# A change to a kernel

A Trainium2 kernel in Tile. Each change is traced through the code before it is run; then its result is given, and at the end why.

## The inputs

The reference program's inputs, by name, type and shape:

~~~text
L0_attn_inputs: float32 [8, 1024, 128]
L0_attn_ln_gamma: float32 [128]
L0_attn_ln_beta: float32 [128]
L0_attn_Wq: float32 [16, 16]
L0_attn_bq: float32 [16]
L0_attn_Wk: float32 [16, 16]
L0_attn_bk: float32 [16]
L0_attn_Wv: float32 [16, 16]
L0_attn_bv: float32 [16]
L0_attn_Wp: float32 [16, 16]
L0_attn_u_bias: float32 [8, 16]
L0_attn_v_bias: float32 [8, 16]
L0_attn_Wo: float32 [128, 128]
L0_attn_bo: float32 [128]
L0_ffn_Wr1: float32 [128, 64]
L0_ffn_br1: float32 [64]
L0_ffn_ln_scale: float32 [64]
L0_ffn_ln_bias: float32 [64]
L0_ffn_Wr2: float32 [64, 8]
L0_ffn_br2: float32 [8]
L0_ffn_W1: float32 [8, 128, 1024]
L0_ffn_b1: float32 [8, 1024]
L0_ffn_W2: float32 [8, 512, 128]
L0_ffn_b2: float32 [8, 128]
~~~

## The kernel

This version passes the check below. Parts that the changes do not touch are left out, as marked.

~~~python
import math
# ... lines 2 to 13 stand in the diff
PSUM = bass.MemoryType.PSUM
P = 128
NB, S, D = 8, 1024, 128
H, DH = 8, 16
HG = 4
NG = H // HG
NT = S // P
NTT = NB * NT
QB = 512
NQ = S // QB
TQ = QB // P
# ... lines 25 to 30 stand in the diff
C_SEL4, C_SELD, C_BM, C_ONE = 1280, 1284, 1288, 1296
C_END = 1297
def _constants():
    div = np.exp(np.arange(0, D, 2, dtype=np.float32) * np.float32(-math.log(10000.0) / D))
    w = div.astype(np.float64)
    cst = np.zeros((P, C_END))
    tab_c = np.ones((P, NG, S + 1))
    tab_s = np.zeros((P, NG, S + 1))
    tab_p = np.zeros((P, NG, S))
    pos = np.arange(S + 1, dtype=np.float64)
    for j in range(HG):
        r = 32 * j
        cst[r:r + DH, C_SEL4 + j] = 1.0
        cst[r + DH, C_SELD + j] = 1.0
        cst[r + DH:r + 32, C_ONE] = 1.0
    for h in range(H):
        g, j = divmod(h, HG)
        cst[DH * h:DH * h + DH, C_BM + h] = 1.0
        for d in range(DH):
            cst[DH * h + d, C_PPAD + 128 * g + 32 * j + d] = 1.0
        for f in range(DH // 2):
            wf = w[DH // 2 * h + f]
            a, b = DH * h + 2 * f, DH * h + 2 * f + 1
            ra, rb = 32 * j + DH + 2 * f, 32 * j + DH + 2 * f + 1
            for kind, delta in ((0, S - 1), (2, -1)):
                base = C_RPAD + 512 * g + 128 * kind
                c, s = math.cos(delta * wf), math.sin(delta * wf)
                cst[a, base + ra], cst[b, base + ra] = c, -s
                cst[a, base + rb], cst[b, base + rb] = s, c
                base += 128
                cst[a, base + rb], cst[b, base + rb] = c, -s
                cst[a, base + ra], cst[b, base + ra] = s, c
            tab_c[ra, g] = tab_c[rb, g] = np.cos(pos * wf)
            tab_s[ra, g] = np.sin(pos * wf)
            tab_s[rb, g] = -np.sin(pos * wf)
            tab_p[ra, g] = np.sin(pos[:S] * wf)
# ... lines 67 to 80 stand in the diff
    while live:
        for item in list(live):
            for _ in range(item[1]):
                try:
                    next(item[0])
                except StopIteration:
                    live.remove(item)
                    break
@with_exitstack
def kernel_body(ctx: ExitStack, tc: tile.TileContext, a: dict, out: bass.AP):
    nc = tc.nc
# ... lines 92 to 97 stand in the diff
    ident = keep.tile([P, P], F32, name="ident")
# ... lines 99 to 112 stand in the diff
    r1 = keep.tile([P, NTT], F32, name="r1")
    def rsqrt(pool, r, var, eps, tag):
        v = pool.tile([P, NTT], F32, name=f"rv_{tag}", tag="rs_v")
        nc.vector.tensor_scalar(v, var, float(eps), None, ALU.add)
        s = pool.tile([P, NTT], F32, name=f"rs_{tag}", tag="rs_s")
        nc.scalar.activation(s, v, AF.Sqrt)
        nc.vector.reciprocal(r, s)
        nc.vector.tensor_tensor(s, r, r, ALU.mult)
        nc.vector.tensor_tensor(s, s, v, ALU.mult)
        nc.vector.tensor_scalar(s, s, -0.5, 1.5, ALU.mult, ALU.add)
        nc.vector.tensor_tensor(r, r, s, ALU.mult)
    def moments(pool, mv, src, n):
        st = pool.tile([P, 6], F32, name=f"st_{n}", tag="bnst")
        nc.vector.bn_stats(st, src)
        nc.vector.bn_aggr(mv[:, n, :], st)
    def col(mv, k):
        return mv[:, :, k:k + 1].rearrange("p n o -> p (n o)")
    with ExitStack() as at:
        acst = at.enter_context(tc.tile_pool(name="acst", bufs=1))
        ps_sc = at.enter_context(tc.tile_pool(name="ps_sc", bufs=2, space=PSUM))
        ps_ms = at.enter_context(tc.tile_pool(name="ps_ms", bufs=3, space=PSUM))
        ps_av = at.enter_context(tc.tile_pool(name="ps_av", bufs=1, space=PSUM))
        def wide(name):
            return ps_sc.tile([P, 2, QB], F32, name=name, tag="sc")
        def bank(name):
            return ps_ms.tile([P, QB], F32, name=name, tag="ms")
        cst = acst.tile([P, C_END], F32, name="cst")
        nc.scalar.dma_start(cst, a["cst"])
        tabc = acst.tile([P, NG, S + 1], F32, name="tabc")
        tabs = acst.tile([P, NG, S + 1], F32, name="tabs")
        tabp = acst.tile([P, NG, S], F32, name="tabp")
        gb = acst.tile([P, 2], F32, name="gb")
        sel4 = cst[:, C_SEL4:C_SEL4 + HG]
        seld = cst[:, C_SELD:C_SELD + HG]
        onecol = cst[:, C_ONE:C_ONE + 1]
        identb = acst.tile([P, P], BF16, name="identb")
        make_identity(nc, identb)
        def mask(name, width, base, chan, step):
            m = acst.tile([P, width], BF16, name=name)
            nc.gpsimd.memset(m, 0.0)
            nc.gpsimd.affine_select(out=m, in_=m, compare_op=ALU.is_ge, fill=BIG, base=base,
                                    pattern=[[step, width]], channel_multiplier=chan)
            return m
        mu = mask("mu", P + 1, -2, -1, 1)
        ml = mask("ml", P, 0, 1, -1)
        wq_p = [acst.tile([P, HG, 32], F32, name=f"wq_p{g}") for g in range(NG)]
        wk_p = [acst.tile([P, HG, 32], F32, name=f"wk_p{g}") for g in range(NG)]
        wv_p = [acst.tile([P, HG, 32], F32, name=f"wv_p{g}") for g in range(NG)]
        wo_p = [acst.tile([P, D], F32, name=f"wo_p{g}") for g in range(NG)]
        wc = [acst.tile([P, 4, P], F32, name=f"wc{g}") for g in range(NG)]
        bias = [acst.tile([P, 6], F32, name=f"bias{g}") for g in range(NG)]
        bv_bc = acst.tile([P, HG, 32], F32, name="bv_bc")
        with tc.tile_pool(name="setup", bufs=1) as sp:
            small = sp.tile([DH, 4, DH], F32, name="small")
            for i, n in enumerate(("Wq", "Wk", "Wv", "Wp")):
                nc.scalar.dma_start(small[:, i, :], a[n])
            sb = sp.tile([DH, 3], F32, name="sb")
            for i, n in enumerate(("bq", "bk", "bv")):
                nc.scalar.dma_start(sb[:, i:i + 1], a[n].rearrange("(p o) -> p o", o=1))
            rep = sp.tile([DH, P], F32, name="rep")
            nc.scalar.dma_start(rep, a["rep"])
            uv = sp.tile([P, 2], F32, name="uv")
            for i, n in enumerate(("u_bias", "v_bias")):
                nc.scalar.dma_start(uv[:, i:i + 1], a[n].rearrange("h (d o) -> (h d) o", o=1))
            for i, n in enumerate(("ln_gamma", "ln_beta")):
                nc.scalar.dma_start(gb[:, i:i + 1], a[n].rearrange("(p o) -> p o", o=1))
            row = sp.tile([1, DH + DR + NE], F32, name="row")
            nc.scalar.dma_start(row[:, 0:DH], a["bv"].rearrange("(o p) -> o p", o=1))
            nc.scalar.dma_start(row[:, DH:DH + DR], a["br1"].rearrange("(o p) -> o p", o=1))
            nc.scalar.dma_start(row[:, DH + DR:], a["br2"].rearrange("(o p) -> o p", o=1))
            for g in range(NG):
                nc.vector.memset(wo_p[g], 0.0)
                for j in range(HG):
                    h = HG * g + j
                    nc.scalar.dma_start(wo_p[g][32 * j:32 * j + DH, :], a["Wo"][DH * h:DH * h + DH, :])
# ... lines 188 to 205 stand in the diff
            rp = sp.tile([P, 67], F32, name="rp")
            nc.vector.tensor_copy(rp, pr[:, 0:67])
            pb = bank("pb")
            nc.tensor.matmul(pb[:, 0:DH + DR + NE], lhsT=ones[0:1, :], rhs=row, start=True, stop=True)
            nc.vector.tensor_copy(rows_bc, pb[:, 0:DH + DR + NE])
            nc.vector.memset(bv_bc, 1.0)
            nc.vector.tensor_copy(bv_bc[:, :, 0:DH], rows_bc[:, 0:DH].unsqueeze(1).to_broadcast([P, HG, DH]))
            def blocks(dst, i, h0, n):
                nc.vector.tensor_tensor(
                    dst,
                    rp[:, DH * i:DH * i + DH].unsqueeze(1).to_broadcast([P, n, DH]),
                    cst[:, C_BM + h0:C_BM + h0 + n].unsqueeze(2).to_broadcast([P, n, DH]),
                    ALU.mult,
                )
            for g in range(NG):
                for i, t in ((0, wq_p[g]), (1, wk_p[g]), (2, wv_p[g])):
                    nc.vector.memset(t, 0.0)
                    blocks(t[:, :, 0:DH], i, HG * g, HG)
            wq_b = sp.tile([P, H, DH], F32, name="wq_b")
            blocks(wq_b, 0, 0, H)
            wp_b = sp.tile([P, H, DH], F32, name="wp_b")
            blocks(wp_b, 3, 0, H)
            pt = bank("pt")
            nc.tensor.transpose(pt[:, 0:P], wq_b.rearrange("p h d -> p (h d)"), ident)
            wqT = sp.tile([P, P], F32, name="wqT")
            nc.vector.tensor_copy(wqT, pt[:, 0:P])
            bcol = sp.tile([P, 2], F32, name="bcol")
            nc.vector.tensor_tensor(bcol, uv, rp[:, 64:65].to_broadcast([P, 2]), ALU.add)
            for g in range(NG):
                ppad = cst[:, C_PPAD + P * g:C_PPAD + P * g + P]
                pg = bank(f"pg{g}")
                nc.tensor.matmul(pg, lhsT=wp_b.rearrange("p h d -> p (h d)"),
                                 rhs=cst[:, C_RPAD + 512 * g:C_RPAD + 512 * g + 512], start=True, stop=True)
                gm = sp.tile([P, 4, P], F32, name=f"gm{g}")
                nc.vector.tensor_copy(gm.rearrange("p k c -> p (k c)"), pg)
                pm = bank(f"pm{g}")
                nc.tensor.matmul(pm, lhsT=wqT, rhs=gm.rearrange("p k c -> p (k c)"), start=True, stop=True)
                nc.vector.tensor_copy(wc[g].rearrange("p k c -> p (k c)"), pm)
                nc.vector.tensor_tensor(wc[g][:, 0, :], wc[g][:, 0, :], wq_p[g].rearrange("p j c -> p (j c)"), ALU.add)
                pc = bank(f"pc{g}")
                for k in range(4):
                    nc.tensor.matmul(pc[:, k:k + 1], lhsT=gm[:, k, :], rhs=bcol[:, 1:2], start=True, stop=(k % 2 == 1))
                    if k % 2 == 0:
                        nc.tensor.matmul(pc[:, k:k + 1], lhsT=ppad, rhs=bcol[:, 0:1], start=False, stop=True)
# ... lines 250 to 260 stand in the diff
            r1b = sp.tile([P, NTT], F32, name="r1b")
            rsqrt(sp, r1, col(mv1, 1), 1e-5, "a")
            nc.vector.tensor_tensor(var2, r1, r1, ALU.mult)
# ... lines 264 to 269 stand in the diff
        def normed(pool, b, mean, r, name):
            sl = slice(b * NT, (b + 1) * NT)
            t = pool.tile([P, NT, D], F32, name=name, tag="xn")
            nc.gpsimd.tensor_tensor(t, xall[:, sl, :], mean[:, sl].unsqueeze(2).to_broadcast([P, NT, D]), ALU.subtract)
            nc.gpsimd.tensor_tensor(t, t, r[:, sl].unsqueeze(2).to_broadcast([P, NT, D]), ALU.mult)
            return t
        def prepare(b):
            xn = normed(ap1, b, col(mv1, 0), r1, f"xn{b}")
            pt = wide(f"xt{b}")
            flat = pt.rearrange("p c q -> p (c q)")
            for n in range(NT):
                nc.tensor.transpose(flat[:, n * P:(n + 1) * P], xn[:, n, :], ident)
            xt = ap2.tile([P, S + 1], F32, name=f"xT{b}", tag="xT")
            nc.scalar.activation(xt[:, 0:S], flat, AF.Identity, bias=gb[:, 1:2], scale=gb[:, 0:1])
            nc.gpsimd.memset(xt[:, S:S + 1], 0.0)
            return xt
        def flat(t):
            return t.rearrange("p j c -> p (j c)")
        def spread(src, name):
            nb = ap1.tile([P, QB], F32, name=f"nb_{name}", tag="nb")
            nc.vector.tensor_copy(nb.rearrange("p (n x) -> p n x", x=32), src.unsqueeze(2).to_broadcast([P, TQ * HG, 32]))
            ps = bank(name)
            for n in range(TQ):
                nc.tensor.transpose(ps[:, n * P:(n + 1) * P], nb[:, n * P:(n + 1) * P], ident)
            return ps
        def project(b, g, xt, s):
            u = f"{b}_{g}"
            ql = ap2.tile([P, S], F32, name=f"ql{u}", tag="ql")
            qu = ap2.tile([P, S], F32, name=f"qu{u}", tag="qu")
            ka = ap2.tile([P, S], F32, name=f"ka{u}", tag="ka")
            vt = ap2.tile([P, S + 1], F32, name=f"vt{u}", tag="vt")
            va = ap2.tile([P, NT, P], F32, name=f"va{u}", tag="va")
            bd = ap2.tile([P, NT, HG], F32, name=f"bd{u}", tag="bd")
            s.update(ql=ql, qu=qu, ka=ka, vt=vt, va=va, bd=bd)
            bs = bias[g]
            for hf in range(NQ):
                c0 = hf * QB
                for up, dst in ((0, ql), (1, qu)):
                    k, o = 2 * up, c0 + up
                    pq = wide(f"pq{u}_{hf}_{up}")
                    if up:
                        nc.tensor.matmul(pq[:, 0, :], lhsT=flat(wq_p[g]), rhs=xt[:, c0:c0 + QB], start=True, stop=False)
                    nc.tensor.matmul(pq[:, 0, :], lhsT=wc[g][:, k, :], rhs=xt[:, o:o + QB], start=not up, stop=True)
                    nc.tensor.matmul(pq[:, 1, :], lhsT=wc[g][:, k + 1, :], rhs=xt[:, o:o + QB], start=True, stop=True)
                    t1 = ap1.tile([P, QB], F32, name=f"t1{u}_{hf}_{up}", tag="t1")
                    t2 = ap1.tile([P, QB], F32, name=f"t2{u}_{hf}_{up}", tag="t2")
                    nc.vector.scalar_tensor_tensor(t1, pq[:, 0, :], bs[:, k:k + 1], tabc[:, g, o:o + QB], ALU.add, ALU.mult)
                    nc.vector.scalar_tensor_tensor(t2, pq[:, 1, :], bs[:, k + 1:k + 2], tabs[:, g, o:o + QB], ALU.add, ALU.mult)
                    nc.gpsimd.tensor_tensor(dst[:, c0:c0 + QB], t1, t2, ALU.add)
                    yield
                pk = wide(f"pk{u}_{hf}")
                nc.tensor.matmul(pk[:, 0, :], lhsT=flat(wk_p[g]), rhs=xt[:, c0:c0 + QB], start=True, stop=True)
                nc.tensor.matmul(pk[:, 1, :], lhsT=flat(wv_p[g]), rhs=xt[:, c0:c0 + QB], start=True, stop=True)
                nc.vector.scalar_tensor_tensor(ka[:, c0:c0 + QB], pk[:, 0, :], bs[:, 4:5], tabp[:, g, c0:c0 + QB], ALU.add, ALU.add)
                nc.scalar.activation(vt[:, c0:c0 + QB], pk[:, 1, :], AF.Identity, bias=bs[:, 5:6])
                yield
            nc.gpsimd.memset(vt[:, S:S + 1], 0.0)
            pd = ap1.tile([P, S], F32, name=f"pd{u}", tag="pd")
            nc.gpsimd.tensor_tensor(pd[:, 0:S - 1], ql[:, 0:S - 1], ka[:, 1:S], ALU.mult)
            nc.gpsimd.memset(pd[:, S - 1:S], BIG)
            pv = wide(f"pv{u}").rearrange("p c (n x) -> p (c n) x", x=P)
            for n in range(NT):
                nc.tensor.matmul(pv[:, n, :], lhsT=xt[:, n * P:(n + 1) * P], rhs=flat(wv_p[g]), start=True, stop=True)
            nc.vector.tensor_tensor(va, pv, flat(bv_bc).unsqueeze(1).to_broadcast([P, NT, P]), ALU.add)
            yield
            pb_ = bank(f"pb{u}")
            for n in range(NT):
                nc.tensor.matmul(pb_[:, n * HG:(n + 1) * HG], lhsT=pd[:, n * P:(n + 1) * P], rhs=sel4, start=True, stop=True)
            nc.vector.tensor_copy(flat(bd), pb_[:, 0:NT * HG])
            yield
        def attend(b, g, s):
            u = f"{b}_{g}"
            ql, qu, ka, vt, va, bd = (s[k] for k in ("ql", "qu", "ka", "vt", "va", "bd"))
            neg = ap2.tile([P, NT, HG], F32, name=f"neg{u}", tag="neg")
            avs = {}
            def score(qt, j):
                r, qc = slice(32 * j, 32 * j + 32), slice(qt * P, qt * P + P)
                dg = bank(f"dg{u}_{qt}_{j}")[:, 0:P]
                t = wide(f"sc{u}_{qt}_{j}")
                above = []
                for c in range(NQ):
# ... lines 351 to 359 left out
                    if hi > lo:
                        above.append((c, lo, hi, k0 + lo - qt * P))
# ... lines 362 to 366 left out
                mx = ap3.tile([P, 3], F32, name=f"mx{u}_{qt}_{j}", tag="mx")
                nc.vector.tensor_reduce(mx[:, 0:1], dg, AX.X, ALU.max)
                nc.vector.tensor_reduce(mx[:, 1:2], tf, AX.X, ALU.max)
                nc.vector.tensor_copy(mx[:, 2:3], bd[:, qt, j:j + 1])
                nm = neg[:, qt, j:j + 1]
                nc.vector.tensor_reduce(nm, mx, AX.X, ALU.max, negate=True)
                et = ap3.tile([P, S], F32, name=f"et{u}_{qt}_{j}", tag="et")
                ed = ap3.tile([P, P], F32, name=f"ed{u}_{qt}_{j}", tag="ed")
                nc.scalar.activation(ed, dg, AF.Exp, bias=nm)
                nc.scalar.activation(et, tf, AF.Exp, bias=nm)
                nc.gpsimd.tensor_tensor(et[:, qc], et[:, qc], ed, ALU.add)
                return qt, j, et
            def turn(qt, j, et):
                eT = ap3.tile([P, NT, P], F32, name=f"eT{u}_{qt}_{j}", tag="eT")
                for c in range(NQ):
                    ps = bank(f"tp{u}_{qt}_{j}_{c}")
                    for n in range(TQ):
                        k = c * QB + n * P
                        nc.tensor.transpose(ps[:, n * P:(n + 1) * P], et[:, k:k + P], ident)
                    dst = eT[:, c * TQ:(c + 1) * TQ, :].rearrange("p n q -> p (n q)")
                    if c == 0:
                        nc.scalar.copy(dst, ps)
                    else:
                        nc.vector.tensor_copy(dst, ps)
                return qt, j, eT
            def weigh(qt, j, eT):
                q, n = divmod(qt, TQ)
                if (n, j) == (0, 0):
                    avs[q] = ps_av.tile([P, QB], F32, name=f"av{u}_{q}", tag="av")
                o = avs[q][32 * j:32 * j + 32, n * P:(n + 1) * P]
                for kt in range(NT):
                    nc.tensor.matmul(o, lhsT=va[:, kt, 32 * j:32 * j + 32], rhs=eT[:, kt, :],
                                     start=(kt == 0), stop=(kt == NT - 1))
                return q if (n, j) == (TQ - 1, HG - 1) else None
            def close(q):
                q0, t0 = q * QB, q * TQ
                eb = ap2.tile([P, TQ * HG], F32, name=f"eb{u}_{q}", tag="eb")
                nc.vector.tensor_tensor(eb, flat(bd[:, t0:t0 + TQ, :]), flat(neg[:, t0:t0 + TQ, :]), ALU.add)
                nc.scalar.activation(eb, eb, AF.Exp)
                ctxt = ap2.tile([P, QB], F32, name=f"cx{u}_{q}", tag="cx")
                nc.vector.tensor_tensor(ctxt, spread(eb, f"sb{u}_{q}"), vt[:, q0 + 1:q0 + 1 + QB], ALU.mult)
                nc.vector.tensor_tensor(ctxt, avs[q], ctxt, ALU.add)
                yield
                pn = bank(f"pn{u}_{q}")
                for n in range(TQ):
                    nc.tensor.matmul(pn[:, n * HG:(n + 1) * HG], lhsT=ctxt[:, n * P:(n + 1) * P], rhs=seld, start=True, stop=True)
                rd = ap2.tile([P, TQ * HG], F32, name=f"rd{u}_{q}", tag="rd")
                nc.vector.reciprocal(rd, pn[:, 0:TQ * HG])
                yield
                nc.vector.tensor_tensor(ctxt, ctxt, spread(rd, f"sr{u}_{q}"), ALU.mult)
                yield
                po = bank(f"po{u}_{q}").rearrange("p (n e) -> p n e", e=D)
                for n in range(TQ):
                    nc.tensor.matmul(po[:, n, :], lhsT=ctxt[:, n * P:(n + 1) * P], rhs=wo_p[g], start=True, stop=True)
                t0 = b * NT + q * TQ
                nc.vector.tensor_tensor(xall[:, t0:t0 + TQ, :], po, xall[:, t0:t0 + TQ, :], ALU.add)
                if g == NG - 1:
                    for n in range(t0, t0 + TQ):
                        moments(ap3, mv2, xall[:, n, :], n)
                yield
            scored, turned, closing = [], [], []
            steps = [(qt, j) for qt in range(NT) for j in range(HG)]
            for i in range(len(steps) + 3):
                if i < len(steps):
                    scored.append(score(*steps[i]))
                if i >= 3:
                    q = weigh(*turned.pop(0))
                    if q is not None:
                        closing.append(close(q))
                if 2 <= i < len(steps) + 2:
                    turned.append(turn(*scored.pop(0)))
                if closing and next(closing[0], 0) == 0:
                    closing.pop(0)
                yield
            for c in closing:
                for _ in c:
                    yield
        units = [(b, g) for b in range(NB) for g in range(NG)]
        xts = {0: prepare(0)}
        state = {n: {} for n in units}
        _interleave((project(0, 0, xts[0], state[0, 0]), 1))
        for i, (b, g) in enumerate(units):
            work = [(attend(b, g, state[b, g]), 4)]
            if i + 1 < len(units):
                nb_, ng = units[i + 1]
                if nb_ not in xts:
                    xts[nb_] = prepare(nb_)
# ... lines 454 to 485 stand in the diff
        rh = rk.tile([P, NTT], F32, name="rh")
        rsqrt(rk, rh, col(mvh, 1), 1e-6, "d")
        lg = rk.tile([P, NTT, NE], F32, name="lg")
        for b in range(NB):
            sl = slice(b * NT, (b + 1) * NT)
            hb = hs[:, sl, :]
            nc.gpsimd.tensor_tensor(hb, hb, col(mvh, 0)[:, sl].unsqueeze(2).to_broadcast([P, NT, DR]), ALU.subtract)
            nc.gpsimd.tensor_tensor(hb, hb, rh[:, sl].unsqueeze(2).to_broadcast([P, NT, DR]), ALU.mult)
            pt = ps_w.tile([P, S], F32, name=f"ht{b}", tag="w")
            for n in range(NT):
                nc.tensor.transpose(pt[0:DR, n * P:(n + 1) * P], hs[:, b * NT + n, :], ident)
            hT = r2p.tile([DR, S], F32, name=f"hT{b}", tag="hT")
            nc.scalar.activation(hT, pt[0:DR, :], AF.Gelu_apprx_tanh, bias=lns[:, 1:2], scale=lns[:, 0:1])
            pl = ps_n.tile([P, NT, NE], F32, name=f"pl{b}", tag="n")
            for n in range(NT):
                nc.tensor.matmul(pl[:, n, :], lhsT=hT[:, n * P:(n + 1) * P], rhs=wr2_sb, start=True, stop=True)
            nc.vector.tensor_tensor(lg[:, sl, :], pl, rows_bc[:, DH + DR:].unsqueeze(1).to_broadcast([P, NT, NE]), ALU.add)
        def over(t):
            return t.unsqueeze(2).to_broadcast([P, NTT, NE])
# ... lines 505 to 515 stand in the diff
        def first(sel, src, m):
            nc.vector.tensor_reduce(m, src, AX.X, ALU.max)
            nc.vector.tensor_tensor(tt, src, over(m), ALU.is_equal)
# ... lines 519 to 585 stand in the diff
    import concourse.bacc as bacc
# ... lines 587 to 592 stand in the diff
        arrays[f"in_{n}"] = v
        aps[n] = nc.dram_tensor(f"in_{n}", v.shape, mybir.dt.from_np(v.dtype), kind="ExternalInput").ap()
    out = nc.dram_tensor("out_0", (NB, S, D), F32, kind="ExternalOutput").ap()
    with tile.TileContext(nc) as tc:
        kernel_body(tc, aps, out)
    r = run_bass_kernel_spmd(nc, [arrays], core_ids=[0])
    return r.results[0]["out_0"]
~~~

## The check

Each version is built for the chip and then run in the instruction-level simulator with its race detector on. The run must end, and the outputs must be finite and agree with the reference within bounds. A version can fail by a data race, a semaphore race, a deadlock, NaN or inf, wrong values, a read of memory that it has not written, or a refusal by the build. The simulator fills memory that was never written with NaN and refuses most reads of bytes that still belong to an earlier tile. Tile gives a tile its slot at its first write; tiles of one tag take their slots in the order in which the code first writes them, while other ready work may be reordered; a deadlock over slots is found when the kernel is built.

## Change 1, to the kernel above

~~~diff
--- before.py
+++ after.py
@@ -2,12 +2,14 @@
 from contextlib import ExitStack
 import numpy as np
 import concourse.bass as bass
+import concourse.bass_types as bass_types
 import concourse.tile as tile
 from concourse import mybir
 from concourse.masks import make_identity
 from concourse._compat import with_exitstack
 F32 = mybir.dt.float32
 BF16 = mybir.dt.bfloat16
+I32 = mybir.dt.int32
 AF = mybir.ActivationFunctionType
 ALU = mybir.AluOpType
 AX = mybir.AxisListType
@@ -25,6 +27,13 @@
 NE, FF = 8, 512
 NFC = FF // P
 DR = 64
+BT = 256
+HB = BT // P
+NPAIR = 2 * NB * S
+NBLK = NPAIR // BT + NE - 1
+REG = NB * S
+XW = D + 2
+WW = 2 * FF + NFC * D + 2 * NFC + 1
 SCALE = 1.0 / math.sqrt(D)
 BIG = -1.0e30
 C_PPAD, C_RPAD = 0, 256
@@ -67,14 +76,11 @@
             tab_p[rb, g] = np.cos(pos[:S] * wf)
     tab_c *= SCALE
     tab_s *= SCALE
-    sel8 = np.zeros((NE, NE, P))
-    for e in range(NE):
-        sel8[e, e] = 1.0
     rep = np.zeros((DH, P))
     for h in range(H):
         rep[np.arange(DH), DH * h + np.arange(DH)] = 1.0
     rev = np.tile(NE - np.arange(NE), (P, 1))
-    out = {"cst": cst, "tab_c": tab_c, "tab_s": tab_s, "tab_p": tab_p, "sel8": sel8, "rep": rep, "rev": rev}
+    out = {"cst": cst, "tab_c": tab_c, "tab_s": tab_s, "tab_p": tab_p, "lt": np.triu(np.ones((P, P)), 1), "rep": rep, "rev": rev}
     return {k: np.ascontiguousarray(v, dtype=np.float32) for k, v in out.items()}
 def _interleave(*gens):
     live = list(gens)
@@ -92,6 +98,9 @@
     x_v = a["inputs"].rearrange("b (n p) e -> p (b n) e", p=P)
     out_v = out.rearrange("b (n p) e -> p (b n) e", p=P)
     keep = ctx.enter_context(tc.tile_pool(name="keep", bufs=1))
+    dram = ctx.enter_context(tc.tile_pool(name="dram", bufs=1, space=bass.MemoryType.DRAM))
+    xs = dram.tile([NE * REG + P, XW], F32, name="xs")
+    ys = dram.tile([NPAIR + P, D], F32, name="ys")
     xall = keep.tile([P, NTT, D], F32, name="xall")
     for b in range(NB):
         nc.sync.dma_start(xall[:, b * NT:(b + 1) * NT, :], x_v[:, b * NT:(b + 1) * NT, :])
@@ -99,14 +108,11 @@
     make_identity(nc, ident)
     ones = keep.tile([P, P], F32, name="ones")
     nc.gpsimd.memset(ones, 1.0)
-    w1_sb = keep.tile([P, NE, 2 * FF], F32, name="w1_sb")
     wr1_sb = keep.tile([P, DR], F32, name="wr1_sb")
     wr2_sb = keep.tile([DR, NE], F32, name="wr2_sb")
     lns = keep.tile([DR, 2], F32, name="lns")
-    sel8 = keep.tile([NE, NE, P], F32, name="sel8")
+    lt = keep.tile([P, P], F32, name="lt")
     rev = keep.tile([P, NE], F32, name="rev")
-    b1T = keep.tile([P, NE, 2 * NFC], F32, name="b1T")
-    b2T = keep.tile([P, NE], F32, name="b2T")
     rows_bc = keep.tile([P, DH + DR + NE], F32, name="rows_bc")
     mv1 = keep.tile([P, NTT, 2], F32, name="mv1")
     mv2 = keep.tile([P, NTT, 2], F32, name="mv2")
@@ -188,18 +194,12 @@
             nc.scalar.dma_start(wo_p[0][DH:DH + 1, :], a["bo"].rearrange("(o p) -> o p", o=1))
             for t, n in ((tabc, "tab_c"), (tabs, "tab_s"), (tabp, "tab_p")):
                 nc.scalar.dma_start(t, a[n])
-            b1r = sp.tile([NE * 2 * NFC, P], F32, name="b1r")
-            nc.gpsimd.dma_start(b1r, a["b1"].rearrange("e (c f) -> (e c) f", f=P))
-            b2r = sp.tile([NE, P], F32, name="b2r")
-            nc.gpsimd.dma_start(b2r, a["b2"])
             nc.gpsimd.dma_start(wr1_sb, a["Wr1"])
             nc.gpsimd.dma_start(wr2_sb, a["Wr2"])
             for i, n in enumerate(("ln_scale", "ln_bias")):
                 nc.gpsimd.dma_start(lns[:, i:i + 1], a[n].rearrange("(p o) -> p o", o=1))
-            nc.gpsimd.dma_start(sel8, a["sel8"])
+            nc.gpsimd.dma_start(lt, a["lt"])
             nc.gpsimd.dma_start(rev, a["rev"])
-            for e in range(NE):
-                nc.gpsimd.dma_start(w1_sb[:, e, :], a["W1"][e])
             pr = bank("pr")
             nc.tensor.matmul(pr[:, 0:64], lhsT=rep, rhs=small.rearrange("p w d -> p (w d)"), start=True, stop=True)
             nc.tensor.matmul(pr[:, 64:67], lhsT=rep, rhs=sb, start=True, stop=True)
@@ -250,11 +250,6 @@
                 nc.tensor.matmul(pc[:, 4:6], lhsT=ppad, rhs=rp[:, 65:67], start=True, stop=True)
                 nc.vector.tensor_copy(bias[g], pc[:, 0:6])
                 nc.vector.tensor_tensor(bias[g][:, 5:6], bias[g][:, 5:6], onecol, ALU.add)
-            pt1 = bank("pt1")
-            nc.tensor.transpose(pt1[:, 0:64], b1r, ident[0:64, 0:64])
-            nc.tensor.transpose(pt1[:, 64:64 + NE], b2r, ident[0:NE, 0:NE])
-            nc.vector.tensor_copy(b1T.rearrange("p e c -> p (e c)"), pt1[:, 0:64])
-            nc.vector.tensor_copy(b2T, pt1[:, 64:64 + NE])
             for n in range(NTT):
                 moments(sp, mv1, xall[:, n, :], n)
             var2 = sp.tile([P, NTT], F32, name="var2")
@@ -264,6 +259,10 @@
             nc.vector.tensor_tensor(var2, var2, col(mv1, 1), ALU.mult)
             rsqrt(sp, r1b, var2, 1e-5, "b")
             nc.vector.tensor_tensor(r1, r1, r1b, ALU.mult)
+        zero = acst.tile([P, 8 * XW], F32, name="zero")
+        nc.vector.memset(zero, 0.0)
+        for r0 in range(0, NE * REG, 8 * P):
+            nc.sync.dma_start(xs[r0:r0 + 8 * P, :].rearrange("(p r) x -> p (r x)", p=P), zero)
         ap1 = at.enter_context(tc.tile_pool(name="ap1", bufs=1))
         ap2 = at.enter_context(tc.tile_pool(name="ap2", bufs=2))
         ap3 = at.enter_context(tc.tile_pool(name="ap3", bufs=3))
@@ -454,32 +453,47 @@
                 work.append((project(nb_, ng, xts[nb_], state[nb_, ng]), 1))
             _interleave(*work)
     fp = ctx.enter_context(tc.tile_pool(name="fp", bufs=1))
-    w2_sb = fp.tile([P, NE, NFC, D], F32, name="w2_sb")
-    for e in range(NE):
-        nc.sync.dma_start(w2_sb[:, e, :, :], a["W2"][e].rearrange("(c f) d -> f c d", f=P))
-    xlT = fp.tile([P, NTT * P], F32, name="xlT")
-    maskT = fp.tile([NE, NTT * P], F32, name="maskT")
+    xs_v = bass_types.dram_disjoint_views(xs, 2 * NTT)
+    ys_v = bass_types.dram_disjoint_views(ys, NBLK * HB)
+    widx = fp.tile([P, NBLK], I32, name="widx")
+    xidx = fp.tile([P, NBLK, HB], I32, name="xidx")
     with ExitStack() as ro:
         rk = ro.enter_context(tc.tile_pool(name="rk", bufs=1))
         r2p = ro.enter_context(tc.tile_pool(name="r2p", bufs=2))
         ps_w = ro.enter_context(tc.tile_pool(name="ps_w", bufs=2, space=PSUM))
         ps_n = ro.enter_context(tc.tile_pool(name="ps_n", bufs=2, space=PSUM))
+        rows = rk.tile([P, NTT, 2, XW], F32, name="rows")
+        dsts = rk.tile([P, NTT, 2], I32, name="dsts")
+        nc.gpsimd.iota(dsts, pattern=[[P, NTT], [NB * S, 2]], base=0, channel_multiplier=1)
+        nc.vector.tensor_copy(rows[:, :, :, D + 1:XW].bitcast(I32), dsts.unsqueeze(3))
+        spare = rk.tile([P, XW], F32, name="spare")
+        nc.gpsimd.memset(spare, 0.0)
+        nc.gpsimd.iota(spare[:, D + 1:XW].bitcast(I32), pattern=[[0, 1]], base=NPAIR, channel_multiplier=1)
+        nc.sync.dma_start(xs[NE * REG:NE * REG + P, :], spare)
+        ltb = rk.tile([P, P], BF16, name="ltb")
+        nc.vector.tensor_copy(ltb, lt)
+        onesb = rk.tile([P, P], BF16, name="onesb")
+        nc.gpsimd.memset(onesb, 1.0)
+        offs = rk.tile([P, NE], F32, name="offs")
+        nc.gpsimd.iota(offs, pattern=[[REG, NE]], base=0, channel_multiplier=0, allow_small_or_imprecise_dtypes=True)
         r2 = rk.tile([P, NTT], F32, name="r2")
         rsqrt(rk, r2, col(mv2, 1), 1e-5, "c")
         hs = rk.tile([P, NTT, DR], F32, name="hs")
         mvh = rk.tile([P, NTT, 2], F32, name="mvh")
         for b in range(NB):
             sl = slice(b * NT, (b + 1) * NT)
-            xn = r2p.tile([P, NT, D], F32, name=f"yn{b}", tag="yn")
+            xn = rows[:, sl, 0, 0:D]
             nc.gpsimd.tensor_tensor(xn, xall[:, sl, :], col(mv2, 0)[:, sl].unsqueeze(2).to_broadcast([P, NT, D]), ALU.subtract)
             nc.gpsimd.tensor_tensor(xn, xn, r2[:, sl].unsqueeze(2).to_broadcast([P, NT, D]), ALU.mult)
+            nc.vector.tensor_copy(rows[:, sl, 1, 0:D], xn)
             pt = ps_w.tile([P, S], F32, name=f"yt{b}", tag="w")
             for n in range(NT):
-                nc.tensor.transpose(pt[:, n * P:(n + 1) * P], xn[:, n, :], ident)
-            nc.scalar.copy(xlT[:, b * S:(b + 1) * S], pt)
+                nc.tensor.transpose(pt[:, n * P:(n + 1) * P], rows[:, b * NT + n, 0, 0:D], ident)
+            xlT = r2p.tile([P, S], F32, name=f"xlT{b}", tag="xlT")
+            nc.scalar.copy(xlT, pt)
             ph = ps_n.tile([P, NT, DR], F32, name=f"ph{b}", tag="n")
             for n in range(NT):
-                nc.tensor.matmul(ph[:, n, :], lhsT=xlT[:, b * S + n * P:b * S + (n + 1) * P], rhs=wr1_sb, start=True, stop=True)
+                nc.tensor.matmul(ph[:, n, :], lhsT=xlT[:, n * P:(n + 1) * P], rhs=wr1_sb, start=True, stop=True)
             nc.vector.tensor_tensor(hs[:, sl, :], ph, rows_bc[:, DH:DH + DR].unsqueeze(1).to_broadcast([P, NT, DR]), ALU.add)
             for n in range(b * NT, (b + 1) * NT):
                 moments(r2p, mvh, hs[:, n, :], n)
@@ -505,11 +519,9 @@
         revb = rev.unsqueeze(1).to_broadcast([P, NTT, NE])
         ex = rk.tile([P, NTT, NE], F32, name="ex")
         tt = rk.tile([P, NTT, NE], F32, name="tt")
-        s1 = rk.tile([P, NTT, NE], F32, name="s1")
-        s2 = rk.tile([P, NTT, NE], F32, name="s2")
+        ss = [rk.tile([P, NTT, NE], F32, name=f"s{k}") for k in range(2)]
         top = rk.tile([P, NTT], F32, name="top")
-        m1 = rk.tile([P, NTT], F32, name="m1")
-        m2 = rk.tile([P, NTT], F32, name="m2")
+        ms = [rk.tile([P, NTT], F32, name=f"m{k}") for k in range(2)]
         nc.vector.tensor_reduce(top, lg, AX.X, ALU.max)
         nc.vector.tensor_tensor(lg, lg, over(top), ALU.subtract)
         nc.scalar.activation(ex, lg, AF.Exp)
@@ -519,67 +531,176 @@
             nc.vector.tensor_tensor(tt, tt, revb, ALU.mult)
             nc.vector.tensor_reduce(top, tt, AX.X, ALU.max)
             nc.vector.tensor_tensor(sel, tt, over(top), ALU.is_equal)
-        first(s1, ex, m1)
-        nc.vector.scalar_tensor_tensor(lg, s1, -4.0, ex, ALU.mult, ALU.add)
-        first(s2, lg, m2)
-        nc.vector.tensor_tensor(s1, s1, s2, ALU.add)
-        nc.vector.tensor_tensor(s1, s1, ex, ALU.mult)
-        nc.vector.tensor_tensor(m1, m1, m2, ALU.add)
-        nc.vector.reciprocal(m2, m1)
-        nc.vector.tensor_tensor(s1, s1, over(m2), ALU.mult)
+        first(ss[0], ex, ms[0])
+        nc.vector.scalar_tensor_tensor(lg, ss[0], -4.0, ex, ALU.mult, ALU.add)
+        first(ss[1], lg, ms[1])
+        sel = rk.tile([P, NTT + 1, NE], BF16, name="sel")
+        nc.vector.tensor_tensor(sel[:, 0:NTT, :], ss[0], ss[1], ALU.add)
+        nc.vector.memset(sel[:, NTT:NTT + 1, :], 0.0)
+        nc.vector.tensor_tensor(top, ms[0], ms[1], ALU.add)
+        nc.vector.reciprocal(top, top)
+        for k in range(2):
+            nc.vector.tensor_tensor(rows[:, :, k, D:D + 1], ms[k].unsqueeze(2), top.unsqueeze(2), ALU.mult)
+        slot = rk.tile([P, NTT, 2], I32, name="slot")
         for b in range(NB):
-            pt = ps_w.tile([P, S], F32, name=f"mt{b}", tag="w")
+            b0 = b * NT
+            pr = ps_n.tile([P, NT + 1, NE], F32, name=f"rank{b}", tag="n")
+            nc.tensor.matmul(pr[:, 0:NT, :], lhsT=ltb, rhs=sel[:, b0:b0 + NT, :], start=True, stop=False)
+            nc.tensor.matmul(pr[:, NT, :], lhsT=ltb, rhs=sel[:, NTT, :], start=False, stop=False)
             for n in range(NT):
-                nc.tensor.transpose(pt[0:NE, n * P:(n + 1) * P], s1[:, b * NT + n, :], ident)
-            nc.vector.tensor_copy(maskT[:, b * S:(b + 1) * S], pt[0:NE, :])
+                nc.tensor.matmul(pr[:, n + 1:NT + 1, :], lhsT=onesb,
+                                 rhs=sel[:, b0 + n:b0 + n + 1, :].to_broadcast([P, NT - n, NE]),
+                                 start=False, stop=(n == NT - 1))
+            pos = r2p.tile([P, NT + 1, NE], F32, name=f"pos{b}", tag="pos")
+            nc.vector.tensor_tensor(pos, pr, offs.unsqueeze(1).to_broadcast([P, NT + 1, NE]), ALU.add)
+            nc.vector.tensor_copy(offs, pos[:, NT, :])
+            for k in range(2):
+                at_ = r2p.tile([P, NT, NE], F32, name=f"at{b}_{k}", tag="at")
+                nc.vector.tensor_tensor(at_, pos[:, 0:NT, :], ss[k][:, b0:b0 + NT, :], ALU.mult)
+                af = r2p.tile([P, NT], F32, name=f"af{b}_{k}", tag="af")
+                nc.vector.tensor_reduce(af, at_, AX.X, ALU.add)
+                nc.vector.tensor_copy(slot[:, b0:b0 + NT, k], af)
+            for n in range(b0, b0 + NT):
+                for k in range(2):
+                    nc.gpsimd.indirect_dma_start(
+                        xs_v[2 * n + k], bass.IndirectOffsetOnAxis(ap=slot[:, n, k:k + 1], axis=0),
+                        rows[:, n, k, :], None)
+        def tab(pattern, name, base=0, chan=0):
+            t = rk.tile([P] + [c for _, c in pattern], F32, name=name)
+            nc.gpsimd.iota(t, pattern=pattern, base=base, channel_multiplier=chan, allow_small_or_imprecise_dtypes=True)
+            return t
+        KB = REG // BT
+        steps = tab([[0, NE], [BT, KB]], "steps")
+        eid = tab([[REG, NE]], "eid")
+        inrow = tab([[0, NBLK], [P, HB]], "inrow", 0, 1)
+        part = tab([[1, 1]], "part", 0, 1)
+        bi = tab([[1, NBLK], [0, NE]], "bi")
+        ee = tab([[0, NBLK], [1, NE]], "ee")
+        cnt = rk.tile([P, NE], F32, name="cnt")
+        nc.vector.tensor_tensor(cnt, offs, eid, ALU.subtract)
+        tk = rk.tile([P, NE, KB], F32, name="tk")
+        nc.vector.tensor_tensor(tk, cnt.unsqueeze(2).to_broadcast([P, NE, KB]), steps, ALU.is_gt)
+        nblk = rk.tile([P, NE], F32, name="nblk")
+        nc.vector.tensor_reduce(nblk, tk, AX.X, ALU.add)
+        ends = rk.tile([P, NE], F32, name="ends")
+        nc.vector.tensor_copy(ends[:, 0:1], nblk[:, 0:1])
+        for e in range(1, NE):
+            nc.vector.tensor_tensor(ends[:, e:e + 1], ends[:, e - 1:e], nblk[:, e:e + 1], ALU.add)
+        done = rk.tile([P, NBLK, NE], F32, name="done")
+        tmp = rk.tile([P, NBLK, NE], F32, name="tmp")
+        eb_ = rk.tile([P, NBLK], F32, name="eb_")
+        kb = rk.tile([P, NBLK], F32, name="kb")
+        cb = rk.tile([P, NBLK], F32, name="cb")
+        def wide_(t):
+            return t.unsqueeze(1).to_broadcast([P, NBLK, NE])
+        nc.vector.tensor_tensor(done, wide_(ends), bi, ALU.is_le)
+        nc.vector.tensor_reduce(eb_, done, AX.X, ALU.add)
+        nc.vector.tensor_tensor(done, done, wide_(nblk), ALU.mult)
+        nc.vector.tensor_reduce(kb, done, AX.X, ALU.add)
+        nc.vector.tensor_tensor(kb, bi[:, :, 0], kb, ALU.subtract)
+        nc.vector.tensor_tensor(tmp, eb_.unsqueeze(2).to_broadcast([P, NBLK, NE]), ee, ALU.is_equal)
+        nc.vector.tensor_tensor(tmp, tmp, wide_(cnt), ALU.mult)
+        nc.vector.tensor_reduce(cb, tmp, AX.X, ALU.add)
+        nc.vector.tensor_scalar(kb, kb, float(BT), None, ALU.mult)
+        rel = rk.tile([P, NBLK, HB], F32, name="rel")
+        ok = rk.tile([P, NBLK, HB], F32, name="ok")
+        def halves(t):
+            return t.unsqueeze(2).to_broadcast([P, NBLK, HB])
+        nc.vector.tensor_tensor(rel, inrow, halves(kb), ALU.add)
+        nc.vector.tensor_tensor(ok, rel, halves(cb), ALU.is_lt)
+        nc.vector.tensor_scalar(cb, eb_, float(REG), part, ALU.mult, ALU.subtract)
+        nc.vector.tensor_tensor(rel, rel, halves(cb), ALU.add)
+        nc.vector.tensor_scalar(rel, rel, float(-NE * REG), None, ALU.add)
+        nc.vector.tensor_tensor(rel, rel, ok, ALU.mult)
+        nc.vector.tensor_scalar(rel, rel, part, float(NE * REG), ALU.add, ALU.add)
+        nc.vector.tensor_copy(xidx, rel)
+        nc.vector.tensor_scalar(eb_, eb_, float(NE - 1), float(P), ALU.min, ALU.mult)
+        nc.vector.tensor_scalar(widx, eb_, part, None, ALU.add)
+    wp = ctx.enter_context(tc.tile_pool(name="wp", bufs=3))
     f2 = ctx.enter_context(tc.tile_pool(name="f2", bufs=2))
     f3 = ctx.enter_context(tc.tile_pool(name="f3", bufs=3))
     ps_h = ctx.enter_context(tc.tile_pool(name="ps_h", bufs=4, space=PSUM))
+    ps_x = ctx.enter_context(tc.tile_pool(name="ps_x", bufs=1, space=PSUM))
     ps_y = ctx.enter_context(tc.tile_pool(name="ps_y", bufs=2, space=PSUM))
-    ps_m = ctx.enter_context(tc.tile_pool(name="ps_m", bufs=2, space=PSUM))
-    TB = 512
-    NTB = NTT * P // TB
-    accs = {}
-    def finish(t, e, gt):
-        mb = ps_m.tile([P, TB], F32, name=f"mb{t}_{e}", tag="m")
-        nc.tensor.matmul(mb, lhsT=sel8[:, e, :], rhs=maskT[:, t * TB:(t + 1) * TB], start=True, stop=True)
-        ms = f2.tile([P, TB], F32, name=f"ms{t}_{e}", tag="ms")
-        nc.scalar.copy(ms, mb)
-        y = ps_y.tile([P, TB], F32, name=f"y{t}_{e}", tag="y")
+    ps_t = ctx.enter_context(tc.tile_pool(name="ps_t", bufs=1, space=PSUM))
+    def fetch(i):
+        wb = wp.tile([P, WW], F32, name=f"wb{i}", tag="wb")
+        nc.gpsimd.indirect_dma_start(wb, None, a["wx"], bass.IndirectOffsetOnAxis(ap=widx[:, i:i + 1], axis=0))
+        xb = wp.tile([P, HB, XW], F32, name=f"xb{i}", tag="xb")
+        for k in range(HB):
+            nc.gpsimd.indirect_dma_start(xb[:, k, :], None, xs, bass.IndirectOffsetOnAxis(ap=xidx[:, i, k:k + 1], axis=0))
+        return wb, xb
+    def turn_in(i, xb):
+        pt = ps_x.tile([P, BT], F32, name=f"xp{i}", tag="x")
+        for k in range(HB):
+            nc.tensor.transpose(pt[:, k * P:(k + 1) * P], xb[:, k, 0:D], ident)
+        xt = f2.tile([P, BT], F32, name=f"xt{i}", tag="xt")
+        nc.vector.tensor_copy(xt, pt)
+        return xt
+    W2_0, B1_0 = 2 * FF, 2 * FF + NFC * D
+    B2_0 = B1_0 + 2 * NFC
+    def hidden(i, wb, xt):
+        gt = f2.tile([P, NFC, BT], F32, name=f"gt{i}", tag="gt")
         for c in range(NFC):
-            nc.tensor.matmul(y, lhsT=w2_sb[:, e, c, :], rhs=gt[:, c, :], start=(c == 0), stop=(c == NFC - 1))
-        if e == 0:
-            accs[t] = f2.tile([P, TB], F32, name=f"acc{t}", tag="acc")
-            nc.vector.scalar_tensor_tensor(accs[t], y, b2T[:, e:e + 1], ms, ALU.add, ALU.mult)
-        else:
-            ty = f2.tile([P, TB], F32, name=f"ty{t}_{e}", tag="ty")
-            nc.vector.scalar_tensor_tensor(ty, y, b2T[:, e:e + 1], ms, ALU.add, ALU.mult)
-            nc.gpsimd.tensor_tensor(accs[t], accs[t], ty, ALU.add)
-        if e == NE - 1:
-            po = ps_m.tile([P, TB], F32, name=f"fo{t}", tag="m")
-            for n in range(TB // P):
-                nc.tensor.transpose(po[:, n * P:(n + 1) * P], accs[t][:, n * P:(n + 1) * P], ident)
-            ot = f2.tile([P, TB // P, D], F32, name=f"ot{t}", tag="ot")
-            sl = slice(t * (TB // P), (t + 1) * (TB // P))
-            nc.vector.tensor_tensor(ot, po.rearrange("p (n e) -> p n e", e=D), xall[:, sl, :], ALU.add)
-            nc.sync.dma_start(out_v[:, sl, :], ot)
-    waiting = None
-    for t in range(NTB):
-        xb = xlT[:, t * TB:(t + 1) * TB]
-        for e in range(NE):
-            gt = f2.tile([P, NFC, TB], F32, name=f"gt{t}_{e}", tag="gt")
-            for c in range(NFC):
-                p2 = ps_h.tile([P, TB], F32, name=f"p2{t}_{e}_{c}", tag="h")
-                nc.tensor.matmul(p2, lhsT=w1_sb[:, e, FF + c * P:FF + (c + 1) * P], rhs=xb, start=True, stop=True)
-                p1 = ps_h.tile([P, TB], F32, name=f"p1{t}_{e}_{c}", tag="h")
-                nc.tensor.matmul(p1, lhsT=w1_sb[:, e, c * P:(c + 1) * P], rhs=xb, start=True, stop=True)
-                gl = f3.tile([P, TB], F32, name=f"gl{t}_{e}_{c}", tag="gl")
-                nc.scalar.activation(gl, p2, AF.Gelu_apprx_tanh, bias=b1T[:, e, NFC + c:NFC + c + 1])
-                nc.vector.scalar_tensor_tensor(gt[:, c, :], p1, b1T[:, e, c:c + 1], gl, ALU.add, ALU.mult)
-            if waiting is not None:
-                finish(*waiting)
-            waiting = (t, e, gt)
-    finish(*waiting)
+            ph = ps_h.tile([P, 2, BT], F32, name=f"h{i}_{c}", tag="h")
+            nc.tensor.matmul(ph[:, 1, :], lhsT=wb[:, FF + c * P:FF + (c + 1) * P], rhs=xt, start=True, stop=True)
+            nc.tensor.matmul(ph[:, 0, :], lhsT=wb[:, c * P:(c + 1) * P], rhs=xt, start=True, stop=True)
+            gl = f3.tile([P, BT], F32, name=f"gl{i}_{c}", tag="gl")
+            nc.scalar.activation(gl, ph[:, 1, :], AF.Gelu_apprx_tanh, bias=wb[:, B1_0 + NFC + c:B1_0 + NFC + c + 1])
+            nc.vector.scalar_tensor_tensor(gt[:, c, :], ph[:, 0, :], wb[:, B1_0 + c:B1_0 + c + 1], gl, ALU.add, ALU.mult)
+        return gt
+    def result(i, wb, xb, gt):
+        y = ps_y.tile([P, BT], F32, name=f"y{i}", tag="y")
+        for c in range(NFC):
+            nc.tensor.matmul(y, lhsT=wb[:, W2_0 + c * D:W2_0 + (c + 1) * D], rhs=gt[:, c, :], start=(c == 0), stop=(c == NFC - 1))
+        yb = f2.tile([P, BT], F32, name=f"yb{i}", tag="yb")
+        nc.scalar.activation(yb, y, AF.Identity, bias=wb[:, B2_0:B2_0 + 1])
+        return i, xb, yb
+    def send(i, xb, yb):
+        pt = ps_t.tile([P, HB, D], F32, name=f"yp{i}", tag="t")
+        for k in range(HB):
+            nc.tensor.transpose(pt[:, k, :], yb[:, k * P:(k + 1) * P], ident)
+        yo = f3.tile([P, HB, D], F32, name=f"yo{i}", tag="yo")
+        nc.vector.tensor_tensor(yo, pt, xb[:, :, D:D + 1].to_broadcast([P, HB, D]), ALU.mult)
+        for k in range(HB):
+            nc.gpsimd.indirect_dma_start(
+                ys_v[HB * i + k], bass.IndirectOffsetOnAxis(ap=xb[:, k, D + 1:XW].bitcast(I32), axis=0),
+                yo[:, k, :], None)
+    got = {i: fetch(i) for i in range(2)}
+    xts = {0: turn_in(0, got[0][1])}
+    gts, ybs = {}, {}
+    for i in range(NBLK + 2):
+        if i < NBLK:
+            gts[i] = hidden(i, got[i][0], xts.pop(i))
+            if i + 1 < NBLK:
+                xts[i + 1] = turn_in(i + 1, got[i + 1][1])
+        if 1 <= i <= NBLK:
+            ybs[i - 1] = result(i - 1, *got.pop(i - 1), gts.pop(i - 1))
+        if 2 <= i:
+            send(*ybs.pop(i - 2))
+        if i + 2 < NBLK:
+            got[i + 2] = fetch(i + 2)
+    fin = ctx.enter_context(tc.tile_pool(name="fin", bufs=2))
+    for b in range(NB):
+        sl = slice(b * NT, (b + 1) * NT)
+        yk = []
+        for k in range(2):
+            t = fin.tile([P, NT, D], F32, name=f"yk{b}_{k}", tag=f"yk{k}")
+            r0 = k * NB * S + b * S
+            (nc.sync, nc.scalar)[k].dma_start(t, ys[r0:r0 + S, :].rearrange("(n p) e -> p n e", p=P))
+            yk.append(t)
+        nc.gpsimd.tensor_tensor(yk[0], yk[0], xall[:, sl, :], ALU.add)
+        nc.vector.tensor_tensor(yk[1], yk[1], yk[0], ALU.add)
+        nc.sync.dma_start(out_v[:, sl, :], yk[1])
+def _expert_rows(w1, w2, b1, b2):
+    w1, w2, b1, b2 = (np.asarray(v, np.float32) for v in (w1, w2, b1, b2))
+    parts = [
+        w1,
+        w2.reshape(NE, NFC, P, D).transpose(0, 2, 1, 3).reshape(NE, P, NFC * D),
+        b1.reshape(NE, 2 * NFC, P).transpose(0, 2, 1),
+        b2[:, :, None],
+    ]
+    return np.concatenate(parts, axis=2).reshape(NE * P, WW)
 _ATTN = ["inputs", "ln_gamma", "ln_beta", "Wq", "bq", "Wk", "bk", "Wv", "bv", "Wp", "u_bias", "v_bias", "Wo", "bo"]
 _FFN = ["Wr1", "br1", "ln_scale", "ln_bias", "Wr2", "br2", "W1", "b1", "W2", "b2"]
 def kernel(**inputs):
@@ -587,6 +708,7 @@
     from concourse.bass_utils import run_bass_kernel_spmd
     nc = bacc.Bacc("TRN2", target_bir_lowering=False, num_devices=1)
     given = {n: inputs[f"L0_attn_{n}"] for n in _ATTN} | {n: inputs[f"L0_ffn_{n}"] for n in _FFN} | _constants()
+    given["wx"] = _expert_rows(*(given.pop(n) for n in ("W1", "W2", "b1", "b2")))
     arrays, aps = {}, {}
     for n, v in given.items():
         v = np.ascontiguousarray(v)
~~~

### Trace

1. The diff, hunk by hunk.
- Imports and constants: `bass_types`, `I32`, BT=256, HB=2, NPAIR=16384, NBLK=64+7=71, REG=8192, XW=130, WW=1024+512+8+1=1545.
- `_constants`: `sel8` goes, `lt` (strict upper triangle) comes.
- DRAM tiles `xs` [65664,130] and `ys` [16512,128]. `keep` loses `w1_sb`, `sel8`, `b1T`, `b2T` and gains `lt`.
- Setup: b1/b2/W1 loads and `pt1` go. `zero` and 64 DMAs into `xs` come.
- Router: `rows`, `dsts`, `spare`, `offs`; `xlT` becomes per batch.
- Top two: `ss`, `ms`, `sel`, rank matmuls, `slot`, scatters to `xs_v`, then tables `widx`, `xidx`.
- Experts: pools wp, f2, f3, ps_h, ps_x, ps_y, ps_t; gathers, matmuls, scatters to `ys_v`; final sum in `fin`.
- Host: `wx` from `_expert_rows`.

2. Removed names. `maskT`, `w2_sb`, `sel8`, `b1T` and `b2T` have no printed reader left. `W1`, `W2`, `b1`, `b2` are popped into `wx`, which is [1024,1545]. Row e*128+p holds W1[e][p], then W2[e] with f on partitions, then b1 by chunk, then b2. Offsets W2_0=1024, B1_0=1536 and B2_0=1544 match.

3. Space. The attention phase sheds 32 KiB of `w1_sb` and 4 KiB of `sel8` and gains 4160 B of `zero`. The router's `rows` is 64*2*130*4=66560 B, after the attention pools have closed and without the former full `xlT` and `w2_sb`. PSUM in the expert phase: 4 banks h, 1 x, 2 y, 1 t = 8. It fits exactly.

4. Coverage of `xs`. `range(0, NE * REG, 8 * P)` gives r0=0, 1024, ..., 64512, each filling 1024 rows. Rows 65536..65663 come from `spare`. Every row that `xidx` can name has bytes, and weights there are zero. For `ys`, `dsts` is n*128+p+8192k, so the final read at `k * NB * S + b * S` finds each row of 0..16383 once.

5. Rank matmuls. Does `start=False` into `pr[:, NT, :]` read stale PSUM? The first matmul, `start=True`, writes columns 0..63 and, per the Trainium skill's PSUM page, clears the bits of the whole bank on its quadrants. Columns 64..71 are then overwritten by the second. For n=0 the ones matmul adds into slots 1..8, for n=4 into 5..8, for n=7 into 8. `lt` as lhsT sums p<m. Slot 8 is the batch total, which becomes the next `offs`. Only the last columns receive `stop=True`; the same page says `last_mm` has no observable effect. All counts are exact: 0/1 in bf16, sums in fp32. Engines reading `pr` come after by tile dependency. Closed.

6. Table arithmetic. For a valid row, `rel` = 128k+p+256*kb, then +8192e-p-65536, times 1, then +p+65536, giving 8192e+256*kb+128k+p. For an invalid row it is 65536+p. Unused blocks have eb=8 and cb=0, so all rows are invalid, and `ALU.min` holds `widx` within 1023. At most sum(ceil(c/256)) ≤ 71 blocks. All values are below 2^24, where the VectorE page says fp32 is exact. The copy of integer bits through DVE as I32 is exact too.

7. Slots of `xb`, bufs=3. At trip i the code calls `fetch(i + 2)`, which needs the slot of xb(i-1), while `send(i-1)` comes at trip i+1. Trip 1: xb3 needs xb0, whose last reader is `send(0)` in trip 2. Is it a cycle? `send(0)` needs yb0 from `result(0)` in trip 1, the first tile of tag "t" and the first "yo". None needs xb3, or any tile of tag "xb" written after it. `turn_in(3)` in trip 2 waits for xb3, but on tag "x", apart from "t". Other ready work may pass the blocked gather, so `send(0)` frees the slot. Trip 40 repeats this: xb42 needs xb39, and `send(39)` needs yb39 from `result(39)`, already listed. On the last trips no fetch remains. No deadlock follows; the loop only runs tighter.

8. Other rings. wb(i-1) ends at `result(i-1)` in trip i, before `fetch(i+2)`. gt, xt and yb with two slots each are consumed one trip later. In `ph` both halves share a bank; each is one complete matmul, so the second's clearing of bits loses nothing.

9. Scatters into `xs_v`. Each (token, k) gets its own slot within its expert's region of 8192, so the 128 views' written rows really are disjoint. The zero fill and `spare` use `xs` itself. How the views inherit the ordering of `xs` is in a helper not printed; no finding rests on that.

10. Scatters into `ys_v`, 71*2=142 views declared disjoint. Is that true of the rows written? Valid rows carry distinct `dsts`. An invalid row has gathered `spare`, whose index is `base=NPAIR, channel_multiplier=1`, i.e. 16384+p. Take an expert whose tail block holds 40 rows: half 0 has invalid partitions 40..127, half 1 all 128. Scatter k=0 writes ys rows 16424..16511, and scatter k=1 writes 16384..16511. Rows 16424..16511 are written by both.

11. Does anything order these two? Both read halves of the same `yo`, and both read `xb`; reads give no order. Their outputs are different views, named as disjoint, so no output dependency is evident. Both are issued from `nc.gpsimd`, but the Trainium skill's DMA page says that two DMAs through the same engine are not ordered, only the completion semaphore orders them. The yo ring of three orders block i with block i+3, not the halves of one block or neighbouring tails.

12. Effect. No line reads rows from 16384 up: the final loads stop at 16383. Both writers put y times a zero weight there, so values and finiteness are untouched. The overlap occurs for any tail of fewer than 128 rows and for every unused block, so some is near certain with real routing. Whether a detector sees row addresses or trusts the views cannot be settled from the printed lines.

13. Remaining operands. `part` as a [P,1] scalar is fp32 in SBUF. Gpsimd touches no PSUM in the new lines. The strided `rows` transpose steps one row in dim 0. Indirect transfers go from gpsimd, as the DMA page requires. No refusal is evident.

14. Weighing. Arithmetic, coverage, PSUM and slots hold. The one fault found is the shared spare rows of `ys`, written by scatters that nothing printed orders, although the views promise disjointness. It is harmless to the result, so the alternative to a reported race is a pass. The forecast is a DRAM data race, held with moderate confidence.

Verdict before the run: it fails with a data race (chance of passing: 47 in 100).

### Result

The version failed with a data race.

~~~text
RaceCondition: Single-core race (core 0)
WRITE(ys_61) without proper synchronization with prior op WRITE(ys_61) that updates DMASW0_49 to 384, but this WRITE only waited on DMASW0_49 >= 368. Both are SDMA packets (numbered per (queue, engine) ring, over the whole run, in the order their producers registered them): prior is packet #184 on SWDGE queue 0 (qPoolDynamic) engine 5; current is packet #185 on SWDGE queue 0 (qPoolDynamic) engine 5: same ring (engine 5), but no packet from #184 up to (not including) #185 carries DMB or WB, and a bit on the later packet itself orders nothing before it. Remedy: DMB or WB on the earlier packet (o [cut]
Prior Instruction I-25015 :  PL DMACopy wait:S[DVE_49]>=3645 out=[dt.float32@ys_61_set:[[128, 16512], [1, 128]]] in=[dt.float32@yo8_25011_set:[[256, 128], [1, 128]], dt.int32@xb8_24787_set+129:[[260, 128], [1, 1]], R[Pool_last_index_25013]] queue=qPoolDynamic mode=Copy oob_is_err=True cce_op=AluOpType.bypass single_packet=False ant_dge_precooked=False  update:S[DMASW0_49]+=16
Current Instruction I-25018 :  PL DMACopy out=[dt.float32@ys_61_set:[[128, 16512], [1, 128]]] in=[dt.float32@yo8_25011_set+128:[[256, 128], [1, 128]], dt.int32@xb8_24787_set+259:[[260, 128], [1, 1]], R[Pool_last_index_25016]] queue=qPoolDynamic mode=Copy oob_is_err=True cce_op=AluOpType.bypass single_packet=False ant_dge_precooked=False  update:S[DMASW1_49]+=16
~~~

## Trying a fix

Steps 10 and 11 found this. Both instructions write `ys_61`: the prior I-25015 reads `yo8` at offset 0 with the index at `xb8` +129, the current I-25018 reads +128 and +259. They are halves 0 and 1 of block 8, most likely the first tail, both sending invalid partitions to row 16384+p.

~~~diff
--- before.py
+++ after.py
@@ -101,5 +101,5 @@
     dram = ctx.enter_context(tc.tile_pool(name="dram", bufs=1, space=bass.MemoryType.DRAM))
     xs = dram.tile([NE * REG + P, XW], F32, name="xs")
-    ys = dram.tile([NPAIR + P, D], F32, name="ys")
+    ys = dram.tile([NPAIR + NBLK * HB * P, D], F32, name="ys")
     xall = keep.tile([P, NTT, D], F32, name="xall")
     for b in range(NB):
@@ -458,4 +458,5 @@
     widx = fp.tile([P, NBLK], I32, name="widx")
     xidx = fp.tile([P, NBLK, HB], I32, name="xidx")
+    spill = fp.tile([P, NBLK, HB], I32, name="spill")
     with ExitStack() as ro:
         rk = ro.enter_context(tc.tile_pool(name="rk", bufs=1))
@@ -615,4 +616,7 @@
         nc.vector.tensor_scalar(rel, rel, part, float(NE * REG), ALU.add, ALU.add)
         nc.vector.tensor_copy(xidx, rel)
+        lane = tab([[HB * P, NBLK], [P, HB]], "lane")
+        nc.vector.tensor_tensor(ok, ok, lane, ALU.mult)
+        nc.vector.tensor_tensor(spill, lane, ok, ALU.subtract)
         nc.vector.tensor_scalar(eb_, eb_, float(NE - 1), float(P), ALU.min, ALU.mult)
         nc.vector.tensor_scalar(widx, eb_, part, None, ALU.add)
@@ -663,7 +667,9 @@
         yo = f3.tile([P, HB, D], F32, name=f"yo{i}", tag="yo")
         nc.vector.tensor_tensor(yo, pt, xb[:, :, D:D + 1].to_broadcast([P, HB, D]), ALU.mult)
+        yd = f3.tile([P, HB, 1], I32, name=f"yd{i}", tag="yd")
+        nc.vector.tensor_tensor(yd, xb[:, :, D + 1:XW].bitcast(I32), spill[:, i, :].unsqueeze(2), ALU.add)
         for k in range(HB):
             nc.gpsimd.indirect_dma_start(
-                ys_v[HB * i + k], bass.IndirectOffsetOnAxis(ap=xb[:, k, D + 1:XW].bitcast(I32), axis=0),
+                ys_v[HB * i + k], bass.IndirectOffsetOnAxis(ap=yd[:, k, :], axis=0),
                 yo[:, k, :], None)
     got = {i: fetch(i) for i in range(2)}
~~~

An invalid row now goes to 16384 + 128*(2i+k) + p, at most 34559, the last row of the enlarged `ys`; a valid row adds 0. So all 142 scatters write disjoint rows, as the views promise. The new tiles take under 2 KiB per partition, and every integer is exact in fp32. Left are the integer add on the bitcast slice and a fault in the final reads that the first race hid. Chance of passing: 83 in 100.

The patched version passed the check.

The run confirms that the patched version passes; it was not run on a chip. It cures the fault: every scatter now has its own rows, the views' promise holds, and no order between the scatters is added. It gives up 18048 more rows of `ys` in DRAM, plus an index add per block that both scatters wait for. Nothing of the change is undone. The shared spare rows of `xs` are only read by the gathers and need no mending.

## Why change 1 failed

The deciding rule is that two writes need an order of their own when they can meet: one ring gives none, as the message and the Trainium skill's DMA page have it, and a promise of disjoint views only removes the wait. Before the change there was no scatter: each expert's result was added into `accs[t]` on chip, and each `ot` went to its own slice of `out_v`.

On a chip the result would be unharmed: by the code both writes carry y times a zero weight, and the final loads stop at row 16383. Not run on a chip.

The trace in hindsight. Steps 10 and 11 decided it and hold: the shared spare rows, then the lack of any order between the two halves of a block.

Step 4's "weights there are zero" holds for the zero fill and the spare rows, since a valid row carries the weight scattered into it. In step 5 the next `offs` is not the batch total alone: `pos` adds the old `offs` to it. Recounted: with 40 valid rows the overlap is 16424..16511, there are at most 64+7=71 blocks, and the PSUM banks are 4+1+2+1=8.

Step 11 rested on the view helper, which is not printed; step 9 left open how the views of `xs` inherit its ordering. The first result settles that the views leave the two `ys` scatters without a wait, and settles step 12's doubt: the detector reports the overlap although the views are declared disjoint. The patched version still writes `xs` and `ys` through the views and passes, so no other race showed behind this one.

To carry over. When indirect scatters write through views declared disjoint, compute the row index of the padding entries as well as the real ones: a shared dummy row breaks the promise even if nobody reads it.
